# A change to a kernel

A Trainium2 kernel in raw Bass. Each change is traced through the code before it is run; then its result is given, and at the end why.

## The inputs

From the reference program:

~~~python
kernel_name = 'mk_seq_preln_d1_jaxref_r2_b5c8cb'
~~~

The reference program's inputs, by name, type and shape:

~~~text
L0_attn_x: float32 [4, 2048, 512]
L0_attn_conv_w: float32 [512, 1, 4]
L0_attn_conv_b: float32 [512]
L0_attn_Win: float32 [512, 80]
L0_attn_b_in: float32 [80]
L0_attn_Wout: float32 [16, 512]
L0_attn_b_out: float32 [512]
L0_attn_A_log: float32 [16]
L0_ffn_w_router: float32 [512, 64]
L0_ffn_b_router: float32 [64]
L0_ffn_we_gate: float32 [64, 512, 256]
L0_ffn_we_up: float32 [64, 512, 256]
L0_ffn_we_down: float32 [64, 256, 512]
L0_ffn_ws_gate: float32 [512, 256]
L0_ffn_ws_up: float32 [512, 256]
L0_ffn_ws_down: float32 [256, 512]
~~~

## The kernel

This version passes the check below. Parts that the changes do not touch are left out, as marked.

~~~python
from contextlib import ExitStack
import concourse.bass as bass
from concourse import mybir
ALU = mybir.AluOpType
ACT = mybir.ActivationFunctionType
AX = mybir.AxisListType
F32 = mybir.dt.float32
F32R = mybir.dt.float32r
BF16 = mybir.dt.bfloat16
I32 = mybir.dt.int32
U32 = mybir.dt.uint32
P = 128
B, L, D = 4, 2048, 512
T = B * L
# ... lines 15 to 17 left out
E, F, TOPK = 64, 256, 8
FC = F // P
GROUPS, TOP_GROUPS = 8, 4
GSIZE = E // GROUPS
# ... lines 22 to 24 left out
ROW = D + E
# ... lines 26 to 28 left out
TILES = T * TOPK // P + E
SUB = 4
WSLOTS = 4
UNROLL = 8
# ... lines 33 to 35 left out
def after(eng, sem, count):
    if not isinstance(count, int) or count > 0:
        eng.wait_ge(sem, count)
def peeled(eng, n, body):
    body(0)
    with eng.Fori(1, n - 1) as i:
        body(i)
    body(n - 1)
def constants(nc, k):
    with ExitStack() as ctx:
        fill = ctx.enter_context(nc.sbuf_tensor("fill", [P, SLOTS // P], I32))
# ... lines 47 to 54 left out
        def _(pool):
            nc.gpsimd.memset(k.ident[:], 0.0).then_inc(cleared, 1)
            nc.gpsimd.memset(k.tri[:], 1.0).then_inc(cleared, 1)
            nc.gpsimd.memset(k.ones[:], 1.0)
# ... lines 59 to 62 left out
            nc.gpsimd.iota(k.slot_base_i[:], [[REGION, E]], base=SLOT0, channel_multiplier=0).then_inc(made, 1)
            nc.gpsimd.iota(k.token_i[:], [[L, SUB]], base=0, channel_multiplier=1).then_inc(made, 1)
            nc.gpsimd.iota(k.tile_i[:], [[P, TILES // P + 1]], base=0, channel_multiplier=1).then_inc(made, 1)
# ... lines 66 to 92 left out
def ssm_inputs(nc, k):
# ... lines 94 to 96 left out
    with ExitStack() as ctx:
        def sb(name, shape, dt=F32):
            return ctx.enter_context(nc.sbuf_tensor(name, shape, dt))
        def ps(name, shape, dt=F32):
            return ctx.enter_context(nc.psum_tensor(name, shape, dt))
        def sem(name):
            return ctx.enter_context(nc.semaphore("a_" + name))
# ... lines 104 to 122 left out
        w_loaded = sem("w_loaded")
# ... lines 124 to 143 left out
        def _(sp):
            sp.dma_start(win[:], k.Win.rearrange("(c p) n -> p c n", p=P)).then_inc(w_loaded, 16)
            sp.dma_start(taps[:], k.conv_w.rearrange("(c p) o t -> p c (o t)", p=P)).then_inc(w_loaded, 16)
            with nc.allow_non_contiguous_dma(reason="512 biases"):
                sp.dma_start(conv_b[:], k.conv_b.rearrange("(c p) -> p c", p=P)).then_inc(w_loaded, 16)
            for j in range(2):
                sp.dma_start(b_pair[0:N_STATE, j:j + 1], k.b_in[0:N_STATE].unsqueeze(1)).then_inc(w_loaded, 16)
            sp.dma_start(b_pair[N_STATE:PROJ, :], k.b_in[N_STATE:5 * N_STATE].rearrange("(n j) -> n j", j=2)) \
                .then_inc(w_loaded, 16)
# ... lines 153 to 167 left out
        def _(v):
            v.sem_inc(normed, SUB)
# ... lines 170 to 174 left out
            v.wait_ge(w_loaded, 16 * 6)
# ... lines 176 to 192 left out
            with v.Fori(0, B * QT) as n:
# ... lines 194 to 202 left out
                for s in range(SUB):
                    v.wait_ge(turned_done, SUB * n + s + 1)
                    nc.vector.tensor_scalar(xn[:, s, :], x_in[:, s, :], moments[:, s, 0:1], rstd[:, s:s + 1],
                                            ALU.subtract, ALU.mult).then_inc(normed, 1)
        @block.tensor
        def _(pe):
            pe.sem_inc(turned_done, SUB)
            pe.sem_inc(product_done, QT)
# ... lines 211 to 239 left out
        def _(act):
            act.sem_inc(xnT_ready, SUB)
            act.sem_inc(proj_ready, 2)
# ... lines 243 to 252 left out
            def keep_product(b, q):
                act.wait_ge(product_done, QT * b + q + 1 + QT)
                if q == 0:
                    after(act, proj_stored, 32 * b)
                nc.scalar.activation(proj[:, QL * q:QL * (q + 1)], product[q % 2][:], ACT.Identity,
                                     bias=bias[:]).then_inc(proj_ready, 1)
            def batch(b):
# ... lines 260 to 265 left out
                nc.scalar.copy(proj[0:PROJ, L - 1:L], b48[:]).then_inc(last_set, 1)
# ... lines 267 to 270 left out
def scan_states(nc, k):
    R = B * N_STATE
    with ExitStack() as ctx:
        def sb(name, shape, dt=F32):
            return ctx.enter_context(nc.sbuf_tensor("s_" + name, shape, dt))
        def sem(name):
            return ctx.enter_context(nc.semaphore("s_" + name))
        part = sb("part", [R, 3, 2, L])
# ... lines 279 to 302 left out
        delta, bm, cm = (part[:, j, 0, :] for j in range(3))
        @block.sync
        def _(sp):
            for b in range(B):
                sp.dma_start(a_log[N_STATE * b:N_STATE * (b + 1), :], k.A_log.unsqueeze(1)).then_inc(loaded, 16)
            for half in range(2):
                for b in range(B):
                    sp.dma_start(part[N_STATE * b:N_STATE * (b + 1), 0, half, :],
                                 k.proj[b, half, 0:N_STATE, :]).then_inc(loaded, 16)
            for j in (1, 2):
                for half in range(2):
                    for b in range(B):
                        sp.dma_start(part[N_STATE * b:N_STATE * (b + 1), j, half, :],
                                     k.proj[b, half, N_STATE * j:N_STATE * (j + 1), :]).then_inc(loaded_bc, 16)
        @block.gpsimd
        def _(pool):
# ... lines 319 to 322 left out
            for x in (1, 2):
                nc.gpsimd.tensor_tensor(part[:, x, 0, :], part[:, x, 0, :], part[:, x, 1, :],
# ... lines 325 to 339 left out
        def _(v):
            v.wait_ge(loaded, 16 * 3 * B)
            nc.vector.tensor_tensor(delta, delta, part[:, 0, 1, :], ALU.add).then_inc(delta_ready, 1)
            v.wait_ge(exp_ready, 1)
            nc.vector.tensor_scalar(is_big[:], e_a[:], A_EPS, None, ALU.is_ge)
            nc.vector.tensor_scalar(is_small[:], e_a[:], A_EPS, None, ALU.is_lt)
# ... lines 346 to 361 left out
            nc.vector.scalar_tensor_tensor(out=t0[:], in0=delta, scalar=0.0, in1=t4[:], op0=ALU.max,
                                           op1=ALU.subtract).then_inc(softplus_ready, 1)
# ... lines 364 to 388 left out
def token_tiles(nc, k):
    G = L // P
    R = B * N_STATE + 1
    with ExitStack() as ctx:
        def sb(name, shape, dt=F32):
            return ctx.enter_context(nc.sbuf_tensor("t_" + name, shape, dt))
        def ps(name, shape, dt=F32):
            return ctx.enter_context(nc.psum_tensor("t_" + name, shape, dt))
        def sem(name):
            return ctx.enter_context(nc.semaphore("t_" + name))
        w_gu = sb("w_gu", [P, 2, DC, F])
        w_down = sb("w_down", [P, FC, D])
        w_r = sb("w_r", [P, DC, 2, E])
# ... lines 402 to 416 left out
        scores = sb("scores", [P, 2, SUB, E])
        biased = sb("biased", [P, SUB, E])
# ... lines 419 to 434 left out
        masked = sb("masked", [P, SUB, E])
        top = sb("top", [P, SUB, TOPK])
        struck = sb("struck", [P, SUB, E])
        chosen = sb("chosen", [P, SUB, E], BF16)
        picked = sb("picked", [P, SUB, E])
        total = sb("total", [P, SUB])
        weights = sb("weights", [P, SUB, E])
        slot = sb("slot", [P, SUB, E])
        key = sb("key", [P, SUB, E])
# ... lines 444 to 448 left out
        ps_r = ps("ps_r", [P, SUB, 2 * E])
# ... lines 450 to 452 left out
        ps_rank = ps("ps_rank", [P, SUB + 1, E])
        w_loaded = sem("w_loaded")
        x_loaded = [sem(f"x_loaded{i}") for i in range(SUB)]
        chs_ready = sem("chs_ready")
        y_done = sem("y_done")
# ... lines 458 to 467 left out
        gu_done = sem("gu_done")
# ... lines 469 to 486 left out
        def walk(eng, step):
# ... lines 488 to 496 left out
            with eng.Fori(2, G // 2 - 1) as n:
# ... lines 498 to 500 left out
        def _(sp):
            for j, w in enumerate((k.ws_gate, k.ws_up)):
                sp.dma_start(w_gu[:, j, :, :], w.rearrange("(p c) f -> p c f", c=DC)).then_inc(w_loaded, 16)
            sp.dma_start(w_down[:], k.ws_down.rearrange("(p c) d -> p c d", c=FC)).then_inc(w_loaded, 16)
            for j in range(2):
                sp.dma_start(w_r[:, :, j, :], k.w_router.rearrange("(p c) e -> p c e", c=DC)).then_inc(w_loaded, 16)
# ... lines 507 to 546 left out
        def _(pool):
            def deviation(g):
                pool.wait_ge(var_ready, g + 1)
                after(pool, normed, SUB * g)
                nc.gpsimd.tensor_tensor(rstd[:], var_eps[:], k.nhalf[:], ALU.pow).then_inc(rstd_ready, 1)
            def scatter(g, half, tiles):
                pool.wait_ge(idx_ready, g + 1)
                pool.sem_inc(scatter_begun, 1)
                for s in tiles:
                    for j in range(TOPK):
                        pool.indirect_dma_start(k.slots, bass.IndirectOffsetOnAxis(slot_idx[:, half, s, j:j + 1], 0),
# ... lines 558 to 572 left out
        def _(pe):
            pe.sem_inc(xt_done, 2 * SUB)
            pe.sem_inc(gu_done, 2)
            pe.sem_inc(ht_done, 2)
            pe.sem_inc(o_done, 2)
            def ssm_out(g, half, s):
# ... lines 579 to 581 left out
                nc.tensor.matmul(ps_y[:], chs[:, half, :], k.wout[:, s, :], start=True, stop=True).then_inc(y_done, 1)
# ... lines 583 to 590 left out
            def gate_up(g, s):
# ... lines 592 to 597 left out
                last.then_inc(gu_done, 1)
# ... lines 599 to 622 left out
            def rank(g):
                pe.wait_ge(chosen_ready, g + 1)
                pe.wait_ge(rank_read, g + 1)
                for s in range(SUB + 1):
                    for t in range(min(s + 1, SUB)):
                        last = nc.tensor.matmul(ps_rank[:, s, :], (k.tri if t == s else k.ones)[:], chosen[:, t, :],
# ... lines 629 to 652 left out
            pe.wait_ge(w_loaded, 16 * 5)
# ... lines 654 to 661 left out
        def _(act):
            act.sem_inc(xT_ready, 1)
            act.sem_inc(scored, SUB)
            act.sem_inc(hT_ready, 1)
            def copy_states(g, half):
                after(act, y_done, SUB * (g - 1))
                nc.scalar.copy(chs[:, half, :], k.states[:, bass.ds(P * g, P)]).then_inc(chs_ready, 1)
            def normalize(g, half, s):
                if s == 0:
                    act.wait_ge(shift_ready, g + 1)
                    after(act, xn_stored[half], 8 * SUB * (g - half))
# ... lines 673 to 675 left out
            def keep_x(g, s):
                i = SUB * g + s
                act.wait_ge(xt_done, i + 1 + 2 * SUB)
                act.wait_ge(gu_done, i + 1)
                nc.scalar.copy(xT[:, s % 2], ps_x[:]).then_inc(xT_ready, 1)
            def sigmoid(g, s):
                i = SUB * g + s
                act.wait_ge(gu_done, i + 3)
                act.wait_ge(h_made, i + 1)
                nc.scalar.activation(sig[:, s % 2, :], ps_gu[s % 2][:, 0, :], ACT.Sigmoid).then_inc(sig_ready, 1)
            def score(g, half, s):
                i = SUB * g + s
                act.wait_ge(r_done, i + 1)
                if s == 0:
                    after(act, weights_ready, g - 1)
                nc.scalar.activation(scores[:, half, s, :], ps_r[:, s, 0:E], ACT.Sigmoid).then_inc(scored, 1)
            def keep_h(g, s):
# ... lines 693 to 695 left out
                nc.scalar.copy(hT[:, s % 2], ps_h[:]).then_inc(hT_ready, 1)
# ... lines 697 to 724 left out
        def _(v):
            v.sem_inc(x1_made, SUB)
            v.sem_inc(h_made, 2)
            v.sem_inc(out_made, 1)
            v.sem_inc(rank_read, 1)
            nc.vector.memset(ones8[:], 1.0)
            def residual(g, half, s):
                v.wait_ge(y_done, SUB * g + s + 1)
                v.wait_ge(x_loaded[s], 16 * g + 16)
                nc.vector.tensor_tensor(x1[:, half, s, :], x_in[:, s, :], ps_y[:], ALU.add).then_inc(x1_made, 1)
            def spread(g, half, tiles):
                v.drain()
                for s in tiles:
# ... lines 738 to 756 left out
            def finish(g, half, s):
                i = SUB * g + s
                v.wait_ge(o_done, i + 3)
                after(v, out_stored[s], 16 * g)
                nc.vector.tensor_tensor(y_out[:, s, :], x1[:, half, s, :], ps_o[:], ALU.add).then_inc(out_made, 1)
            def group_scores(g, half):
                v.wait_ge(scored, SUB * (g + 1) + SUB)
                nc.vector.tensor_tensor(biased[:], scores[:, half], k.router_bias[:].unsqueeze(1).to_broadcast(
                    [P, SUB, E]), ALU.add)
# ... lines 766 to 818 left out
            def weigh(g, half):
# ... lines 820 to 826 left out
                nc.vector.reciprocal(total[:], total[:])
                v.drain()
                after(v, weights_stored, 16 * SUB * g)
                nc.vector.scalar_tensor_tensor(out=weights[:], in0=picked[:], scalar=ROUTED_SCALE,
                                               in1=total[:].unsqueeze(2).to_broadcast([P, SUB, E]),
                                               op0=ALU.mult, op1=ALU.mult).then_inc(weights_ready, 1)
            def place(g, half):
                v.wait_ge(rank_done, g + 1)
                nc.vector.tensor_tensor(slot[:], ps_rank[:, 0:SUB, :],
                                        k.slot_next[:].unsqueeze(1).to_broadcast([P, SUB, E]), ALU.add)
                v.drain()
                nc.vector.tensor_tensor(key[:], slot[:], chosen[:], ALU.mult)
                nc.vector.tensor_tensor(k.slot_next[:], k.slot_next[:], ps_rank[:, SUB, :],
                                        ALU.add).then_inc(rank_read, 1)
                v.drain()
                for s in range(SUB):
                    nc.vector.max(key8[:, s, :], key[:, s, :])
                v.drain()
                after(v, scattered[half], 8 * SUB * TOPK * (g - half))
                nc.vector.tensor_copy(slot_idx[:, half], key8[:])
                nc.vector.tensor_copy(token_idx[:, half], k.token_f[:])
                v.drain()
                nc.vector.tensor_scalar(k.token_f[:], k.token_f[:], float(P), None, ALU.add).then_inc(idx_ready, 1)
            def step(g, half, s, behind, ahead):
                if s < 2 and ahead >= 1:
                    for t in (2 * s, 2 * s + 1):
                        residual(g + 1, 1 - half, t)
                    spread(g + 1, 1 - half, (2 * s, 2 * s + 1))
                if s == 1 and ahead >= 1:
                    variance()
                if s == 2 and ahead >= 1:
                    shifts(g + 1)
                if s == 0 and behind >= 2:
                    place(g - 2, half)
                hidden(g, s)
                if behind >= 1:
                    if s == 0:
                        group_scores(g - 1, 1 - half)
                    elif s == 1:
                        open_groups()
                    elif s == 2:
                        choose(g - 1)
                    else:
                        weigh(g - 1, 1 - half)
                if s > 0:
                    finish(g, half, s - 1)
                elif behind >= 1:
                    finish(g - 1, 1 - half, SUB - 1)
            for s in range(SUB):
                residual(0, 0, s)
            spread(0, 0, range(SUB))
            variance()
            shifts(0)
            walk(v, step)
            finish(G - 1, 1, SUB - 1)
            place(G - 2, 0)
            group_scores(G - 1, 1)
            open_groups()
            choose(G - 1)
            weigh(G - 1, 1)
            place(G - 1, 1)
def tile_table(nc, k):
    Q = TILES // P + 1
    with ExitStack() as ctx:
        def sb(name, shape, dt=F32):
            return ctx.enter_context(nc.sbuf_tensor("q_" + name, shape, dt))
        count = sb("count", [P, E])
        ones = sb("ones", [P, E])
        begun_i = sb("begun_i", [P, E], I32)
        tiles = sb("tiles", [P, E])
        used = sb("used", [P, E])
        upto = sb("upto", [P, E])
        last = sb("last", [P, 1])
        this = sb("this", [P, Q])
        before = sb("before", [P, Q])
        expert = sb("expert", [P, Q])
        order = sb("order", [P, Q])
        order_before = sb("order_before", [P, Q])
        first = sb("first", [P, Q])
        order_i = sb("order_i", [P, Q], I32)
# ... lines 907 to 916 stand in the diff
        ps_ids = [ctx.enter_context(nc.psum_tensor(f"q_ps_ids{q}", [P, P], F32)) for q in range(Q)]
        made = ctx.enter_context(nc.semaphore("q_made"))
        stored = ctx.enter_context(nc.semaphore("q_stored"))
        rows_ready = ctx.enter_context(nc.semaphore("q_rows_ready"))
        lists_loaded = [ctx.enter_context(nc.semaphore(f"q_lists_loaded{q}")) for q in range(Q)]
        lists_ready = ctx.enter_context(nc.semaphore("q_lists_ready"))
        ids_turned = ctx.enter_context(nc.semaphore("q_ids_turned"))
        block = ctx.enter_context(nc.Block())
        @block.vector
        def _(v):
            nc.vector.memset(ones[:], 1.0)
            nc.vector.tensor_tensor(count[:], k.slot_next[:], k.slot_base[:], ALU.subtract)
            v.drain()
            nc.vector.tensor_scalar(begun_i[:], count[:], float(P - 1), None, ALU.add)
            v.drain()
            nc.vector.tensor_scalar(begun_i[:], begun_i[:], P.bit_length() - 1, None, ALU.logical_shift_right)
            v.drain()
            nc.vector.tensor_copy(tiles[:], begun_i[:])
            v.drain()
# ... lines 936 to 941 stand in the diff
            nc.vector.tensor_scalar(this[:], k.tile_f[:], last[:], None, ALU.min)
            nc.vector.tensor_scalar(before[:], before[:], last[:], None, ALU.min)
            nc.vector.tensor_scalar(alive[:], k.tile_f[:], last[:], None, ALU.is_le)
            v.drain()
            for q in range(Q):
                for j, (tile, what, of) in enumerate(((this, expert, ones), (this, order, used),
# ... lines 948 to 954 stand in the diff
            nc.vector.scalar_tensor_tensor(out=start[:], in0=start[:], scalar=float(P), in1=before[:], op0=ALU.mult,
                                           op1=ALU.add)
            v.drain()
            nc.vector.tensor_tensor(start[:], start[:], alive[:], ALU.mult)
            nc.vector.tensor_copy(order_i[:], order[:])
            nc.vector.tensor_tensor(order_before[:], order_before[:], order[:], ALU.not_equal)
            nc.vector.tensor_scalar(before[:], k.tile_f[:], 0.0, None, ALU.is_equal)
            v.drain()
            nc.vector.tensor_scalar(list_row[:], start[:], 1.0 / P, float((E * REGION + SLOT0) // P), ALU.mult,
                                    ALU.add).then_inc(rows_ready, 1)
            nc.vector.tensor_tensor(first[:], first[:], k.tile_f[:], ALU.subtract)
            nc.vector.tensor_scalar(place_i[:], order_i[:], WSLOTS - 1, None, ALU.bitwise_and)
            nc.vector.tensor_tensor(new[:], order_before[:], before[:], ALU.max)
            v.drain()
            nc.vector.tensor_tensor(first[:], first[:], alive[:], ALU.mult)
            nc.vector.tensor_copy(place[:], place_i[:])
            nc.vector.scalar_tensor_tensor(out=new[:], in0=expert[:], scalar=2.0, in1=new[:], op0=ALU.mult, op1=ALU.add)
            v.drain()
# ... lines 973 to 978 stand in the diff
                v.wait_ge(lists_loaded[q], 16)
                nc.vector.tensor_copy(lists_f[:, q, :], lists[:, q, :]).then_inc(lists_ready, 1)
            for q in range(Q):
                v.wait_ge(ids_turned, q + 1)
                nc.vector.tensor_copy(k.tile_ids[:, q, :], ps_ids[q][:])
        @block.gpsimd
        def _(pool):
            pool.wait_ge(rows_ready, 1)
            for q in range(Q):
                pool.indirect_dma_start(lists[:, q, :], None, k.slots.rearrange("(r c) o -> r (c o)", c=P),
                                        bass.IndirectOffsetOnAxis(list_row[:, q:q + 1], 0)) \
                    .then_inc(lists_loaded[q], 16)
        @block.tensor
        def _(pe):
            for q in range(Q):
                pe.wait_ge(lists_ready, q + 1)
                nc.tensor.transpose(ps_ids[q][:], lists_f[:, q, :], k.ident[:]).then_inc(ids_turned, 1)
        @block.sync
        def _(sp):
            sp.wait_ge(made, 1)
            sp.dma_start(k.table.rearrange("(q p) f -> p q f", p=P), table[:]).then_inc(stored, 16)
            sp.wait_ge(stored, 16)
            sp.dma_start(k.tiles[:], k.table.rearrange("t f -> (t f)").unsqueeze(0)).then_inc(stored, 16)
            sp.wait_ge(stored, 32)
# ... lines 1003 to 1009 stand in the diff
            return ctx.enter_context(nc.sbuf_tensor("e_" + name, shape, dt))
        def ps(name, shape, dt=F32):
            return ctx.enter_context(nc.psum_tensor("e_" + name, shape, dt))
        def sem(name):
            return ctx.enter_context(nc.semaphore("e_" + name))
        W = 2 * DC * F + FC * D
        DOWN = 2 * DC * F
        w_raw = sb("w_raw", [P, 2, W])
        w_high = sb("w_high", [P, WSLOTS, W], F32R)
        w_low = sb("w_low", [P, WSLOTS, W], F32R)
        x_ids = sb("x_ids", [P, UNROLL], U32)
        y_ids = sb("y_ids", [P, UNROLL], U32)
        x = sb("x", [P, XS, ROW])
        weight = sb("weight", [P, XS])
        xT_high = sb("xT_high", [P, 2, DC, P], F32R)
        xT_low = sb("xT_low", [P, 2, DC, P], F32R)
        silu = sb("silu", [P, 2, F])
        h = sb("h", [P, 2, F])
        hT_high = sb("hT_high", [P, 2, FC, P], F32R)
        hT_low = sb("hT_low", [P, 2, FC, P], F32R)
        y = sb("y", [P, YS, D])
        ps_x = [ps(f"ps_x{i}", [P, DC, P]) for i in range(2)]
# ... lines 1032 to 1038 stand in the diff
        retired = sem("retired")
        pool_begun = sem("pool_begun")
        sp_begun = sem("sp_begun")
        act_begun = sem("act_begun")
        dve_begun = sem("dve_begun")
# ... lines 1044 to 1050 stand in the diff
        gu_done = sem("gu_done")
        silu_ready = sem("silu_ready")
        h_made = sem("h_made")
        ht_done = sem("ht_done")
        hT_high_ready = sem("hT_high_ready")
        hT_low_ready = sem("hT_low_ready")
        y_done = sem("y_done")
        y_made = sem("y_made")
        block = ctx.enter_context(nc.Block())
        def walk(eng, step):
            for s in range(UNROLL):
                step(s, s)
            with eng.Fori(1, TILES // UNROLL - 1) as n:
                for s in range(UNROLL):
                    step(UNROLL * n + s, s)
            for s in range(UNROLL):
                step(TILES - UNROLL + s, s)
# ... lines 1068 to 1074 stand in the diff
                self.eng, self.held = eng, [None] * UNROLL
            def load(self, i, s):
                if exists(i):
                    word = entry(self.eng, i, 0, 2 * WSLOTS * E - 1)
                    self.held[s % UNROLL] = [self.eng.snap(word & (WSLOTS - 1)), word]
            def place(self, s):
                return self.held[s][0]
            def is_new(self, s):
                return (self.held[s][1] & WSLOTS) > 0
            def expert(self, s):
                return self.held[s][1] // (2 * WSLOTS)
        def split_weights(eng, words, s, move):
            half = eng.snap(words.place(s) & 1)
            with eng.If(words.is_new(s)):
                move(half, words.place(s))
        @block.sync
        def _(sp):
            words = Words(sp)
            def load_weights(i, s):
# ... lines 1094 to 1105 stand in the diff
            def step(i, s):
                if exists(i - RETIRE):
                    retire(i - RETIRE, (s - RETIRE) % UNROLL)
                if exists(i + AHEAD_W):
                    load_weights(i + AHEAD_W, (s + AHEAD_W) % UNROLL)
            sp.sem_inc(retired, 1)
            for i in range(AHEAD_W):
                load_weights(i, i)
            walk(sp, step)
            for i in range(RETIRE, 0, -1):
                retire(TILES - i, UNROLL - i)
        @block.gpsimd
        def _(pool):
            def gather(i, s):
                pool.wait_ge(ids_ready, i + 1)
                after(pool, xt_done, i - XS + 1)
                after(pool, weight_ready, i - XS + 1)
                pool.sem_inc(pool_begun, 1)
                pool.indirect_dma_start(x[:, s % XS, :], None, k.rows, bass.IndirectOffsetOnAxis(x_ids[:, s:s + 1], 0)) \
                    .then_inc(gathered[s % XS], 16)
            def add(i, s):
                first = entry(pool, i, 1, TILES)
                pool.wait_ge(y_made, i + 1)
                pool.wait_ge(retired, first)
                pool.sem_inc(pool_begun, 1)
                pool.indirect_dma_start(k.out, bass.IndirectOffsetOnAxis(y_ids[:, s:s + 1], 0), y[:, s % YS, :], None,
                                        compute_op=ALU.add).then_inc(added[s % YS], 16)
            def step(i, s):
                if exists(i + AHEAD_X):
                    gather(i + AHEAD_X, (s + AHEAD_X) % UNROLL)
                if exists(i - 2):
                    add(i - 2, (s - 2) % UNROLL)
            for i in range(AHEAD_X):
                gather(i, i)
            walk(pool, step)
            for i in (2, 1):
                add(TILES - i, UNROLL - i)
            for j in range(YS):
                pool.wait_ge(added[j], 16 * TILES // YS)
        @block.tensor
        def _(pe):
            words = Words(pe)
            def turn_x(i, s):
                pe.wait_ge(gathered[s % XS], 16 // XS * (i - s % XS) + 16)
                after(pe, xT_low_ready, i - 1)
                chunks = x[:, s % XS, 0:D].rearrange("p (q c) -> p c q", c=DC)
                for c in range(DC):
                    last = nc.tensor.transpose(ps_x[s % 2][:, c, :], chunks[:, c, :], k.ident[:])
                last.then_inc(xt_done, 1)
            def gate_up(i, s):
# ... lines 1156 to 1162 stand in the diff
                for x, w in ((xT_high, high), (xT_high, low), (xT_low, high)):
                    if x is xT_low:
                        pe.wait_ge(xT_low_ready, i + 1)
                    for c in range(DC):
                        last = nc.tensor.matmul(ps_gu[s % 2][:], x[:, s % 2, c, :], w[:, c], start=(n == 0),
                                                stop=(n == 3 * DC - 1))
                        n += 1
                last.then_inc(gu_done, 1)
            def down(i, s):
# ... lines 1172 to 1177 stand in the diff
                for x, w in ((hT_high, high), (hT_high, low), (hT_low, high)):
                    if x is hT_low:
                        pe.wait_ge(hT_low_ready, i + 1)
                    for c in range(FC):
                        last = nc.tensor.matmul(ps_y[s % 2][:], x[:, s % 2, c, :], w[:, c], start=(n == 0),
                                                stop=(n == 3 * FC - 1))
                        n += 1
                last.then_inc(y_done, 1)
            def turn_h(i, s):
                pe.wait_ge(h_made, i + 1)
                after(pe, hT_low_ready, i - 1)
                chunks = h[:, s % 2, :].rearrange("p (q c) -> p c q", c=FC)
                for c in range(FC):
                    last = nc.tensor.transpose(ps_h[s % 2][:, c, :], chunks[:, c, :], k.ident[:])
                last.then_inc(ht_done, 1)
            def step(i, s):
                if s == 0:
                    words.load(i - 2, s - 2)
                    words.load(i - 1, s - 1)
                    words.load(i, s)
                if exists(i + 1):
                    turn_x(i + 1, (s + 1) % UNROLL)
                gate_up(i, s)
                if s + 1 < UNROLL:
                    words.load(i + 1, s + 1)
                if exists(i - 1):
                    turn_h(i - 1, (s - 1) % UNROLL)
                if exists(i - 2):
                    down(i - 2, (s - 2) % UNROLL)
            turn_x(0, 0)
            walk(pe, step)
            turn_h(TILES - 1, UNROLL - 1)
            for i in (2, 1):
                down(TILES - i, UNROLL - i)
# ... lines 1212 to 1226 stand in the diff
                after(act, gu_done, i - 1)
                nc.scalar.copy(xT_high[:, s % 2], ps_x[s % 2][:]).then_inc(xT_high_ready, 1)
                after(act, y_made, i - XS + 1)
                nc.scalar.copy(weight[:, s % XS:s % XS + 1], x[:, s % XS, bass.ds(e + D, 1)]).then_inc(weight_ready, 1)
            def activate(i, s):
                act.wait_ge(gu_done, i + 1)
                after(act, h_made, i - 1)
                nc.scalar.activation(silu[:, s % 2, :], ps_gu[s % 2][:, 0, :], ACT.Silu).then_inc(silu_ready, 1)
            def keep_h(i, s):
                act.wait_ge(ht_done, i + 1)
                after(act, y_done, i - 1)
                nc.scalar.copy(hT_high[:, s % 2], ps_h[s % 2][:]).then_inc(hT_high_ready, 1)
            def take_ids(i, s):
                nc.scalar.copy(x_ids[:, s:s + 1], all_ids[:, bass.ds(i, 1)]).then_inc(ids_ready, 1)
# ... lines 1241 to 1246 stand in the diff
                    keep_x(i + 1, (s + 1) % UNROLL)
                activate(i, s)
# ... lines 1249 to 1273 stand in the diff
                nc.vector.tensor_tensor(xT_low[:, s % 2], ps_x[s % 2][:], xT_high[:, s % 2].bitcast(F32),
                                        ALU.subtract).then_inc(xT_low_ready, 1)
            def keep_h_low(i, s):
                v.wait_ge(hT_high_ready, i + 1)
                after(v, y_done, i - 1)
                nc.vector.tensor_tensor(hT_low[:, s % 2], ps_h[s % 2][:], hT_high[:, s % 2].bitcast(F32),
                                        ALU.subtract).then_inc(hT_low_ready, 1)
            def hidden(i, s):
                v.wait_ge(silu_ready, i + 1)
                after(v, ht_done, i - 1)
                nc.vector.tensor_tensor(h[:, s % 2, :], silu[:, s % 2, :], ps_gu[s % 2][:, 1, :],
                                        ALU.mult).then_inc(h_made, 1)
            def scale(i, s):
                v.wait_ge(y_done, i + 1)
                v.wait_ge(weight_ready, i + 1)
                after(v, added[s % YS], 16 // YS * (i - s % YS))
                nc.vector.tensor_copy(y_ids[:, s:s + 1], all_ids[:, bass.ds(i, 1)])
# ... lines 1291 to 1297 stand in the diff
                if exists(i - 1):
# ... lines 1299 to 1309 stand in the diff
            for i in (2, 1):
                scale(TILES - i, UNROLL - i)
def program(nc, x, conv_w, conv_b, Win, b_in, Wout, b_out, A_log, w_router, b_router,
            we_gate, we_up, we_down, ws_gate, ws_up, ws_down, out):
    with ExitStack() as ctx:
        def sb(name, shape, dt=F32):
            return ctx.enter_context(nc.sbuf_tensor(name, shape, dt))
        k = Shared()
        k.x_blocks = x.rearrange("b (j p) d -> b j p d", p=P)
        k.conv_w = conv_w
        k.conv_b = conv_b
        k.Win = Win
        k.b_in = b_in
        k.Wout = Wout
        k.b_out = b_out
        k.A_log = A_log
        k.w_router = w_router
        k.b_router = b_router
        k.we_gate = we_gate
        k.we_up = we_up
        k.we_down = we_down
        k.ws_gate = ws_gate
        k.ws_up = ws_up
        k.ws_down = ws_down
        k.out = out
# ... lines 1335 to 1341 stand in the diff
        k.nhalf = sb("nhalf", [P, SUB])
        k.euler = sb("euler", [P, 1])
        k.slot_base_i = sb("slot_base_i", [P, E], I32)
        k.slot_base = sb("slot_base", [P, E])
        k.slot_next = sb("slot_next", [P, E])
        k.token_i = sb("token_i", [P, SUB], I32)
        k.token_f = sb("token_f", [P, SUB])
        k.tile_i = sb("tile_i", [P, TILES // P + 1], I32)
        k.tile_f = sb("tile_f", [P, TILES // P + 1])
# ... lines 1351 to 1357 stand in the diff
        scan_states(nc, k)
        token_tiles(nc, k)
        tile_table(nc, k)
        expert_tiles(nc, k)
_INS = ["L0_attn_x", "L0_attn_conv_w", "L0_attn_conv_b", "L0_attn_Win", "L0_attn_b_in", "L0_attn_Wout", "L0_attn_b_out",
        "L0_attn_A_log", "L0_ffn_w_router", "L0_ffn_b_router", "L0_ffn_we_gate", "L0_ffn_we_up", "L0_ffn_we_down",
        "L0_ffn_ws_gate", "L0_ffn_ws_up", "L0_ffn_ws_down"]
def kernel(**inputs):
    import numpy as np
    import concourse.bacc as bacc
    from concourse.bass_utils import run_bass_kernel_spmd
    nc = bacc.Bacc("TRN2", target_bir_lowering=False, num_devices=1)
    arrays, args = {}, []
    for name in _INS:
        a = np.ascontiguousarray(inputs[name])
        arrays["in_" + name] = a
        args.append(nc.dram_tensor("in_" + name, a.shape, mybir.dt.from_np(a.dtype), kind="ExternalInput").ap())
    args.append(nc.dram_tensor("out_0", (T + P, D), F32, kind="ExternalOutput").ap())
    program(nc, *args)
    result = run_bass_kernel_spmd(nc, [arrays], core_ids=[0])
    return result.results[0]["out_0"][:T].reshape(B, L, D)
~~~

## The check

Each version is built for the chip and then run in the instruction-level simulator with its race detector on. The run must end, and the outputs must be finite and agree with the reference within bounds. A version can fail by a data race, a semaphore race, a deadlock, NaN or inf, wrong values, a read of memory that it has not written, or a refusal by the build. The simulator fills memory that was never written with NaN and refuses most reads of bytes that still belong to an earlier tile.

## Change 1, to the kernel above

~~~diff
--- before.py
+++ after.py
@@ -907,10 +907,14 @@
         place_i = sb("place_i", [P, Q], I32)
         place = sb("place", [P, Q])
         new = sb("new", [P, Q])
-        scrap = sb("scrap", [P, 4 * Q, E])
+        scrap = sb("scrap", [P, 5 * Q, E])
         alive = sb("alive", [P, Q])
         start = sb("start", [P, Q])
-        table = sb("table", [P, Q, 2], I32)
+        order_of = sb("order_of", [P, E])
+        two_before = sb("two_before", [P, Q])
+        freed = sb("freed", [P, Q])
+        reused = sb("reused", [P, Q])
+        table = sb("table", [P, Q, 3], I32)
         list_row = sb("list_row", [P, Q], U32)
         lists = sb("lists", [P, Q, P], U32)
         lists_f = sb("lists_f", [P, Q, P])
@@ -936,6 +940,7 @@
             nc.vector.tensor_scalar(used[:], tiles[:], 1.0, None, ALU.min)
             nc.vector.tensor_tensor_scan(upto[:], ones[:], tiles[:], 0.0, ALU.mult, ALU.add)
             v.drain()
+            nc.vector.tensor_tensor_scan(order_of[:], ones[:], used[:], 0.0, ALU.mult, ALU.add)
             nc.vector.tensor_scalar(last[:], upto[:, E - 1:E], -1.0, None, ALU.add)
             nc.vector.tensor_scalar(before[:], k.tile_f[:], -1.0, None, ALU.add)
             v.drain()
@@ -948,7 +953,15 @@
                                                       (before, order_before, used), (this, first, tiles))):
                     nc.vector.scalar_tensor_tensor(out=scrap[:, 4 * q + j, :], in0=upto[:], scalar=tile[:, q:q + 1],
                                                    in1=of[:], op0=ALU.is_le, op1=ALU.mult, accum_out=what[:, q:q + 1])
-            v.drain()
+            nc.vector.tensor_tensor(order_of[:], order_of[:], used[:], ALU.subtract)
+            v.drain()
+            nc.vector.tensor_scalar(two_before[:], order[:], -2.0, None, ALU.add)
+            nc.vector.tensor_scalar(reused[:], order[:], 2.0, None, ALU.is_ge)
+            v.drain()
+            for q in range(Q):
+                nc.vector.scalar_tensor_tensor(out=scrap[:, 4 * Q + q, :], in0=order_of[:],
+                                               scalar=two_before[:, q:q + 1], in1=tiles[:], op0=ALU.is_lt,
+                                               op1=ALU.mult, accum_out=freed[:, q:q + 1])
             nc.vector.tensor_tensor(start[:], k.tile_f[:], first[:], ALU.subtract)
             nc.vector.tensor_scalar(before[:], expert[:], float(REGION), float(-E * REGION), ALU.mult, ALU.add)
             v.drain()
@@ -973,6 +986,8 @@
             nc.vector.scalar_tensor_tensor(out=table[:, :, 0], in0=new[:], scalar=float(WSLOTS), in1=place[:],
                                            op0=ALU.mult, op1=ALU.add)
             nc.vector.scalar_tensor_tensor(out=table[:, :, 1], in0=first[:], scalar=1.0, in1=k.tile_f[:],
+                                           op0=ALU.add, op1=ALU.add)
+            nc.vector.scalar_tensor_tensor(out=table[:, :, 2], in0=freed[:], scalar=1.0, in1=reused[:],
                                            op0=ALU.add, op1=ALU.add)
             v.drain().then_inc(made, 1)
             for q in range(Q):
@@ -1003,7 +1018,8 @@
 def expert_tiles(nc, k):
     XS, YS = 8, 8
     AHEAD_IDS, AHEAD_X = 7, 5
-    AHEAD_W, AHEAD_SPLIT = 4, 2
+    AHEAD_W, AHEAD_SPLIT = 7, 3
+    WS = 8
     RETIRE = 3
     with ExitStack() as ctx:
         def sb(name, shape, dt=F32):
@@ -1032,7 +1048,7 @@
         ps_gu = [ps(f"ps_gu{i}", [P, 2, F]) for i in range(2)]
         ps_h = [ps(f"ps_h{i}", [P, FC, P]) for i in range(2)]
         ps_y = [ps(f"ps_y{i}", [P, D]) for i in range(2)]
-        w_loaded = [sem(f"w_loaded{i}") for i in range(4)]
+        w_loaded = [sem(f"w_loaded{i}") for i in range(WS)]
         ids_ready = sem("ids_ready")
         gathered = [sem(f"gathered{i}") for i in range(XS)]
         added = [sem(f"added{i}") for i in range(YS)]
@@ -1044,7 +1060,7 @@
         xt_done = sem("xt_done")
         PARTS = (slice(0, DOWN), slice(DOWN, W))
         w_high_ready = [sem(f"w_high_ready{part}") for part in range(2)]
-        w_low_ready = sem("w_low_ready")
+        w_low_ready = [sem(f"w_low_ready{part}") for part in range(2)]
         xT_high_ready = sem("xT_high_ready")
         xT_low_ready = sem("xT_low_ready")
         weight_ready = sem("weight_ready")
@@ -1068,7 +1084,8 @@
         def exists(i):
             return not isinstance(i, int) or 0 <= i < TILES
         def entry(eng, i, field, most):
-            return eng.value_load(k.tiles[0:1, bass.ds(2 * i + field, 1)], min_val=field, max_val=most)
+            return eng.value_load(k.tiles[0:1, bass.ds(3 * i + field, 1)], min_val=min(field, 1),
+                                  max_val=most)
         all_ids = k.tile_ids[:].rearrange("p q t -> p (q t)")
         class Words:
             def __init__(self, eng):
@@ -1094,12 +1111,13 @@
                 words.load(i, s)
                 e = sp.snap(words.expert(s), min_val=0, max_val=E - 1)
                 half = sp.snap(words.place(s) & 1)
-                after(sp, w_low_ready, i - 1)
+                after(sp, w_high_ready[0], i - WS + 1)
+                sp.wait_ge(w_low_ready[1], entry(sp, i, 2, TILES + 2))
                 sp.sem_inc(sp_begun, 1)
                 for at, w in ((0, k.we_gate), (DC * F, k.we_up), (DOWN, k.we_down)):
                     sp.dma_start(w_raw[:, bass.ds(half, 1), at:at + DC * F],
                                  w[bass.ds(e, 1)].rearrange("o (p c) f -> p o (c f)", p=P),
-                                 cond=words.is_new(s)).then_inc(w_loaded[s % 4], 16)
+                                 cond=words.is_new(s)).then_inc(w_loaded[s % WS], 16)
             def retire(i, s):
                 sp.wait_ge(added[s % YS], 16 // YS * (i - s % YS) + 16)
                 sp.sem_inc(retired, 1)
@@ -1156,7 +1174,7 @@
                 place = words.place(s)
                 high, low = (w[:, bass.ds(place, 1), 0:DOWN].rearrange("p o (j c f) -> p c (o j) f", j=2, c=DC)
                              for w in (w_high, w_low))
-                pe.wait_ge(w_low_ready, i + 1)
+                pe.wait_ge(w_low_ready[0], i + 1)
                 pe.wait_ge(xT_high_ready, i + 1)
                 after(pe, h_made, i - 1)
                 n = 0
@@ -1172,6 +1190,7 @@
                 place = words.place(s)
                 high, low = (w[:, bass.ds(place, 1), DOWN:W].rearrange("p o (c d) -> p c (o d)", c=FC)
                              for w in (w_high, w_low))
+                pe.wait_ge(w_low_ready[1], i + 2)
                 pe.wait_ge(hT_high_ready, i + 1)
                 after(pe, y_made, i - 1)
                 n = 0
@@ -1212,15 +1231,17 @@
         @block.scalar
         def _(act):
             words = Words(act)
-            def split_high(i, s):
-                words.load(i, s)
-                act.wait_ge(w_loaded[s % 4], 12 * (i - s % 4) + 48)
-                after(act, y_done, i - WSLOTS + 1)
-                for part in range(2):
-                    act.sem_inc(act_begun, 1)
-                    split_weights(act, words, s, lambda half, place: nc.scalar.copy(
-                        w_high[:, bass.ds(place, 1), PARTS[part]], w_raw[:, bass.ds(half, 1), PARTS[part]]))
-                    act.drain().then_inc(w_high_ready[part], 1)
+            def split_high(i, s, part):
+                if part == 0:
+                    words.load(i, s)
+                    act.wait_ge(w_loaded[s % WS], 48 // WS * (i - s % WS) + 48)
+                    after(act, gu_done, i - WSLOTS + 1)
+                else:
+                    after(act, y_done, i - WSLOTS + 1)
+                act.sem_inc(act_begun, 1)
+                split_weights(act, words, s, lambda half, place: nc.scalar.copy(
+                    w_high[:, bass.ds(place, 1), PARTS[part]], w_raw[:, bass.ds(half, 1), PARTS[part]]))
+                act.drain().then_inc(w_high_ready[part], 1)
             def keep_x(i, s):
                 e = act.snap(words.expert(s), min_val=0, max_val=E - 1)
                 act.wait_ge(xt_done, i + 1)
@@ -1241,6 +1262,7 @@
             def step(i, s):
                 if s == 0:
                     words.load(i + 1, s + 1)
+                    words.load(i + 2, s + 2)
                 if exists(i + AHEAD_IDS):
                     take_ids(i + AHEAD_IDS, (s + AHEAD_IDS) % UNROLL)
                 if exists(i + 1):
@@ -1249,25 +1271,28 @@
                 if exists(i - 1):
                     keep_h(i - 1, (s - 1) % UNROLL)
                 if exists(i + AHEAD_SPLIT):
-                    split_high(i + AHEAD_SPLIT, (s + AHEAD_SPLIT) % UNROLL)
+                    split_high(i + AHEAD_SPLIT, (s + AHEAD_SPLIT) % UNROLL, 0)
+                if exists(i + AHEAD_SPLIT - 2):
+                    split_high(i + AHEAD_SPLIT - 2, (s + AHEAD_SPLIT - 2) % UNROLL, 1)
             for i in range(AHEAD_IDS):
                 take_ids(i, i)
             for i in range(AHEAD_SPLIT):
-                split_high(i, i)
+                split_high(i, i, 0)
+                if i < AHEAD_SPLIT - 2:
+                    split_high(i, i, 1)
             keep_x(0, 0)
             walk(act, step)
             keep_h(TILES - 1, UNROLL - 1)
         @block.vector
         def _(v):
             words = Words(v)
-            def split_low(i, s):
-                for part in range(2):
-                    v.wait_ge(w_high_ready[part], i + 1)
-                    v.sem_inc(dve_begun, 1)
-                    split_weights(v, words, s, lambda half, place: nc.vector.tensor_tensor(
-                        w_low[:, bass.ds(place, 1), PARTS[part]], w_raw[:, bass.ds(half, 1), PARTS[part]],
-                        w_high[:, bass.ds(place, 1), PARTS[part]].bitcast(F32), ALU.subtract))
-                v.drain().then_inc(w_low_ready, 1)
+            def split_low(i, s, part):
+                v.wait_ge(w_high_ready[part], i + 1)
+                v.sem_inc(dve_begun, 1)
+                split_weights(v, words, s, lambda half, place: nc.vector.tensor_tensor(
+                    w_low[:, bass.ds(place, 1), PARTS[part]], w_raw[:, bass.ds(half, 1), PARTS[part]],
+                    w_high[:, bass.ds(place, 1), PARTS[part]].bitcast(F32), ALU.subtract))
+                v.drain().then_inc(w_low_ready[part], 1)
             def keep_low(i, s):
                 v.wait_ge(xT_high_ready, i + 1)
                 after(v, gu_done, i - 1)
@@ -1291,7 +1316,10 @@
                 nc.vector.tensor_scalar(y[:, s % YS, :], ps_y[s % 2][:], weight[:, s % XS:s % XS + 1], None,
                                         ALU.mult).then_inc(y_made, 1)
             def step(i, s):
-                words.load(i + AHEAD_SPLIT, s + AHEAD_SPLIT)
+                if s == 0:
+                    words.load(i, s)
+                    words.load(i + 1, s + 1)
+                words.load(i + AHEAD_SPLIT - 1, s + AHEAD_SPLIT - 1)
                 if exists(i + 1):
                     keep_low(i + 1, (s + 1) % UNROLL)
                 hidden(i, s)
@@ -1299,11 +1327,13 @@
                     keep_h_low(i - 1, (s - 1) % UNROLL)
                 if exists(i - 2):
                     scale(i - 2, (s - 2) % UNROLL)
-                if exists(i + AHEAD_SPLIT):
-                    split_low(i + AHEAD_SPLIT, (s + AHEAD_SPLIT) % UNROLL)
-            for i in range(AHEAD_SPLIT):
+                if exists(i + AHEAD_SPLIT - 1):
+                    split_low(i + AHEAD_SPLIT - 1, (s + AHEAD_SPLIT - 1) % UNROLL, 0)
+                split_low(i, s, 1)
+            v.sem_inc(w_low_ready[1], 1)
+            for i in range(AHEAD_SPLIT - 1):
                 words.load(i, i)
-                split_low(i, i)
+                split_low(i, i, 0)
             keep_low(0, 0)
             walk(v, step)
             keep_h_low(TILES - 1, UNROLL - 1)
@@ -1335,7 +1365,7 @@
         k.proj = nc.dram_tensor("ssm_proj", [B, 2, PROJ, L], F32).ap()
         k.rows = nc.dram_tensor("token_rows", [T + P, ROW], F32).ap()
         k.slots = nc.dram_tensor("slot_tokens", [SLOTS, 1], U32).ap()
-        k.table = nc.dram_tensor("tile_table", [(TILES // P + 1) * P, 2], I32).ap()
+        k.table = nc.dram_tensor("tile_table", [(TILES // P + 1) * P, 3], I32).ap()
         k.ident = sb("ident", [P, P])
         k.tri = sb("tri", [P, P], BF16)
         k.ones = sb("ones", [P, P], BF16)
@@ -1351,7 +1381,7 @@
         k.router_bias = sb("router_bias", [P, E])
         k.wout = sb("wout", [B * N_STATE + 1, B, D])
         k.states = sb("states", [B * N_STATE + 1, L])
-        k.tiles = sb("tiles", [1, (TILES // P + 1) * P * 2], I32)
+        k.tiles = sb("tiles", [1, (TILES // P + 1) * P * 3], I32)
         k.tile_ids = sb("tile_ids", [P, TILES // P + 1, P])
         constants(nc, k)
         ssm_inputs(nc, k)
~~~

### Trace

1. The hunks in order.
   - tile_table tiles: `scrap` grows to 5Q rows; `order_of`, `two_before`, `freed`, `reused` are new; `table` gets a third field.
   - tile_table vector code: a second scan, a subtract, two small ops, Q accumulating ops, and a write of field 2.
   - Constants: `AHEAD_W` 4 to 7, `AHEAD_SPLIT` 2 to 3, `WS = 8`.
   - `w_loaded` becomes 8 semaphores and `w_low_ready` becomes two.
   - `entry` has stride 3.
   - Sync: the reuse wait for `w_raw` is now a value from the table.
   - Tensor: `gate_up` waits for part 0, `down` for part 1.
   - Scalar and vector: the two parts are split at different steps, and register reloads are added.
   - `k.table` and `k.tiles` get 3 words per tile.

2. Sizes. TILES = 8192*8/128 + 64 = 576, so Q = 5. `scrap` rows 4q+j end at 19 and 4Q+q covers 20..24 of 25. The DRAM table has 640 rows of 3, `k.tiles` 1920 words. The largest index is 3*575+2 = 1727. `k.tiles` grows by 2560 bytes. In the expert phase W = 3072. `w_raw`, `w_high`, `w_low` take 122880 bytes, x 18432, y 16384, xT 8192, hT 4096, silu and h 4096: 174080. The printed shared tiles add about 28.7 KB. That is near 203 KB against about 213 KB (208 KiB usable in the Trainium skill's SBUF page). The gap exceeds 5 KiB.

3. Does `order_of` hold what it needs? The scan reads `used` after a drain and gives the inclusive sum; the subtract follows two drains and gives the rank of each used expert. `order` is an accumulator output and is read by `two_before` only after `v.drain()`. `two_before` is drained before it serves as a pointer scalar. This matters, since the Trainium skill (VectorE page) says the pipeline DRAIN alone does not make such a statistic visible; the explicit drains are there. `freed` is read many drains later. All operands are SBUF tiles starting at partition 0.

4. What is the value of field 2? For a tile of rank o, `freed` sums `tiles` where rank < o-2, which is the first tile f of the expert of rank o-2. Unused experts add 0. For o >= 2 the field is f+1+1 = f+2. For o = 0 or 1 it is 0+1+0 = 1. `v.sem_inc(w_low_ready[1], 1)` makes 1 available at once, and the semaphore reaches j+2 after `split_low(j, s, 1)`. So f+2 means tile f is wholly split. The bounds min 1 and max 578 hold.

5. Is that enough to overwrite `w_raw`? Half is `place & 1`, the parity of the rank, so rank o replaces rank o-2, which was copied only at its first tile f (`is_new`). The vector engine's part 1 waits for `w_high_ready[1] >= f+1`, so the scalar reads are drained too; part 0 of f was drained earlier on both queues. The write-after-read is ordered.

6. Load counting. Three DMAs add 48 per tile, and each semaphore serves every eighth tile: `48 // WS * (i - s % WS) + 48` gives 48 for tile 7, 96 for tile 8. Can tile 8 add to `w_loaded[0]` while tile 0 is awaited? `after(sp, w_high_ready[0], i - WS + 1)` gives 1 for tile 8, reached only after the scalar engine's wait for tile 0. No mixing.

7. Reuse of `w_high` and `w_low`. Part 0 of tile i waits `gu_done >= i-3`, so gate_up through i-4 is done. Rank o-4's last tile is at most i-4, as the three ranks between have at least a tile each. Part 1 waits `y_done >= i-3` likewise. The vector writes come after `w_high_ready[part]` and inherit those waits. Matmul reads: part 0 waits i+1, and down waits `w_low_ready[1] >= i+2`, which fits the initial 1.

8. Held registers. Scalar, s=0 reloads slots 1 and 2, `split_high` loads slot 3. At s=5 it loads slot 0 with i+8's word, used by `keep_x` and part 1 at s=7. Vector, s=0 loads 0, 1, 2; at s=6 slot 0 is loaded for part 0, and part 1 at s=7 uses slot 7 loaded at s=5. No slot is overwritten before its last use.

9. First trips. Scalar prologue: part 0 of 0, 1, 2 and part 1 of 0. Vector prologue: part 0 of 0 and 1. Vector step 0: part 0 of 2 (`w_high_ready[0] >= 3`, met), part 1 of 0. Scalar step 0 makes part 0 of 3 and part 1 of 1. The end: scalar part 1 reaches 575 in step 574; vector part 1 of 575 gives 577, which `down(575)` awaits.

10. Can the table wait close a cycle? The load of tile i, first of rank o, needs vector step f finished. That step first does `split_low(f+2, ..., 0)`, which needs tile f+2 loaded. If f+2 >= i the sync queue would wait on itself. i-f is the number of tiles of ranks o-2 and o-1, so this needs two neighbouring used experts of one tile each (at most 128 tokens each). The mean is 65536/64 = 1024 tokens, 8 tiles. With a sum of 3 or more, f+2 is loaded before i. The hazard is real but depends on the drawn routing, which no line shows to be so skewed.

11. Other scheduling cycles. Scalar part 1 of i+1 in step i waits `y_done >= i-2`, the down of i-3 in tensor step i-1, needing vector part 1 of i-3: earlier. `hidden(f)` needs `activate(f)`, before scalar step f's own wait for tile f+3. Tile f+2 comes in scalar step f-1. This holds for a middle trip such as i = 100.

12. Does the retire chain stall? `add(F)` for an expert's first tile F needs retirement through F-1, in sync step F+2, after load F+8. That load needs vector step f' <= F+5 when the sum is at least 3. The gathers issued before `add(F)` reach F+7, enough for `keep_low` at step F+5. `scale` there needs `added` only for tiles before F. For dead tiles F is the tile itself, with an older f'. No cycle.

13. Weighing: the riskiest new access is the early DMA into `w_raw`, closed by `sp.wait_ge(w_low_ready[1], entry(sp, i, 2, TILES + 2))` with value f+2. What remains is a deadlock only for two adjacent nearly empty experts, improbable at 8 tiles on average. The forecast is that the version passes.

Verdict before the run: it passes the check (chance of passing: 83 in 100).

### Result

The version passed the check. It also gave the right result on a Trainium2 chip.

## Why change 1 passed

A near version failed with a semaphore race:

~~~text
SemaphoreRace: SP (I-5796) increments semaphore 183:e_w_loaded0 from 48 to 64 and is not ordered after Activation (I-9974)'s wait for it >= 48, which can be met by SP (I-5308) (incremented it to 16), SP (I-5315) (incremented it to 32), SP (I-5322) (incremented it to 48) and also by SP (I-5315) (incremented it to 32), SP (I-5322) (incremented it to 48) and this update: on hardware the wait may pass after either.
~~~

From that version to this one:

~~~diff
--- before.py
+++ after.py
@@ -1112,4 +1112,5 @@
                 e = sp.snap(words.expert(s), min_val=0, max_val=E - 1)
                 half = sp.snap(words.place(s) & 1)
+                after(sp, w_high_ready[0], i - WS + 1)
                 sp.wait_ge(w_low_ready[1], entry(sp, i, 2, TILES + 2))
                 sp.sem_inc(sp_begun, 1)
~~~

The place most easily broken is the sharing of `w_loaded[s % WS]` by tiles 0 and 8. Tile 0 posts three increments of 16, and the scalar engine waits for `48 // WS * (i - s % WS) + 48` = 48. Tile 8's first increment moves the same semaphore from 48 to 64.

The passing version puts `after(sp, w_high_ready[0], i - WS + 1)` before those loads. For tile 8 it waits for 1, a count posted by `act.drain().then_inc(w_high_ready[part], 1)`, which stands after the scalar engine's wait for tile 0.

The near version lacks only that line. Its message names the 48 to 64 increment (I-5796) as not ordered after the Activation wait (I-9974). That increment with only two of the three earlier ones could meet the wait. The likely reading is tile 8 against tile 0; the message gives no tile numbers. The remaining `sp.wait_ge(w_low_ready[1], entry(sp, i, 2, TILES + 2))` guards the reuse of `w_raw`. It is 1, met at once, for every tile of the first two used experts, so it does not pace the semaphore.

The rule comes from the message. The Trainium skill's DMA page agrees: DMAs in flight on one semaphore can fill each other's count.

The trace in hindsight. The forecast was right. Step 6 decided it: it asks whether tile 8 can add to `w_loaded[0]` while tile 0 is awaited, and closes with the line the near version lacks. Step 13 ranks the `w_raw` overwrite as riskiest, which is another wait.

Step 10's stall needs two neighbouring used experts of one tile each. The pass settles only that this routing did not stall; skewed routing is not run. Step 10 rests on the mean of 8 tiles; the build settles that the tiles fit.

To carry over. When a change lets loads run further ahead on a ring of semaphores, check separately that buffer reuse is ordered and that each semaphore's next round of increments comes after the consumer's wait for the previous round, or after the increments which that wait counted. A wait that protects the buffer need not protect the count.
